# A change to a kernel

A Trainium2 kernel in raw Bass. Each change is traced through the code before it is run; then its result is given, and at the end why.

## The inputs

The reference program's inputs, by name, type and shape:

~~~text
L0_attn_x: float32 [8, 256, 128]
L0_attn_Wq: float32 [128, 128]
L0_attn_bq: float32 [128]
L0_attn_Wk: float32 [128, 128]
L0_attn_Wv: float32 [128, 128]
L0_attn_Wo: float32 [128, 128]
L0_attn_bo: float32 [128]
L0_ffn_router_W: float32 [2, 128, 6]
L0_ffn_router_b: float32 [2, 6]
L0_ffn_gate_bias: float32 [2, 6]
L0_ffn_exp_Wup: float32 [6, 128, 128]
L0_ffn_exp_bup: float32 [6, 128]
L0_ffn_exp_Wg: float32 [6, 128, 128]
L0_ffn_exp_bg: float32 [6, 128]
L0_ffn_exp_Wdown: float32 [6, 128, 128]
L0_ffn_exp_bdown: float32 [6, 128]
L0_ffn_share_Wup: float32 [128, 256]
L0_ffn_share_bup: float32 [256]
L0_ffn_share_Wg: float32 [128, 128]
L0_ffn_share_bg: float32 [128]
L0_ffn_share_Wdown: float32 [128, 128]
L0_ffn_share_bdown: float32 [128]
L0_ffn_norm_w: float32 [2, 128]
~~~

## The kernel

This version passes the check below. Parts that the changes do not touch are left out, as marked.

~~~python
from contextlib import ExitStack
import concourse.bass as bass
from concourse import mybir
F32 = mybir.dt.float32
F32R = mybir.dt.float32r
BF16 = mybir.dt.bfloat16
ALU = mybir.AluOpType
ACT = mybir.ActivationFunctionType
AX = mybir.AxisListType
P = 128
B, S, D = 8, 256, 128
H, HD = 16, 8
TB = S // P
NT = B * TB
GT = 4
NG = NT // GT
GW = GT * P
U = 4
HU = H // U
NBANK = 3 * U
# ... lines 21 to 26 stand in the diff
NS = 2
N = E + NS
FF_EPS = 1e-6
ROUTER_STEPS = 14
ROUTER_FIRST = 5
def program(nc, x, Wq, bq, Wk, Wv, Wo, bo, router_W, router_b, gate_bias, exp_Wup, exp_bup, exp_Wg, exp_bg,
            exp_Wdown, exp_bdown, share_Wup, share_bup, share_Wg, share_bg, share_Wdown, share_bdown, norm_w,
            ident_c, causal_c, alibi_c, unit_c, before_c, out):
    ctx = ExitStack()
    with ctx:
        def sb(name, shape, dt=F32):
            return ctx.enter_context(nc.sbuf_tensor(name, shape, dt))
        def sem(name):
            return ctx.enter_context(nc.semaphore(name))
        banks = ctx.enter_context(nc.psum_tensor("banks", [P, 8, 512], F32))
        ident = sb("ident", [P, P])
        ident_bf = sb("ident_bf", [P, P], BF16)
        causal = sb("causal", [P, P])
        step = sb("step", [1, 2])
        causal_bf = sb("causal_bf", [P, 4, P], BF16)
        w_in = sb("w_in", [P, 3, P])
        wqs = sb("wqs", [P, P])
        w_hi = sb("w_hi", [P, 3, P], F32R)
        w_lo = sb("w_lo", [P, 3, P], F32R)
        wo = sb("wo", [P, P])
        bo_all = sb("bo_all", [P, P])
        bq_row = sb("bq_row", [1, P])
        bq_perm = sb("bq_perm", [1, P])
        scale_one = sb("scale_one", [1, 1])
        bq_col = sb("bq_col", [P, 1])
        minus_half = sb("minus_half", [P, GT])
        x_sb = sb("x_sb", [P, NT, D])
        xb_sb = sb("xb_sb", [P, NT, D])
        v_sb = sb("v_sb", [P, NT, D])
# ... lines 61 to 63 left out
        q_hi = sb("q_hi", [P, 2, GW], F32R)
        q_lo = sb("q_lo", [P, 2, GW], F32R)
        k_hi = sb("k_hi", [P, 2, GW], F32R)
        k_lo = sb("k_lo", [P, 2, GW], F32R)
        up_w = sb("up_w", [P, N, P])
        gate_w = sb("gate_w", [P, E + 1, P])
        up_t = sb("up_t", [P, N, P])
        down_w = sb("down_w", [P, E + 1, P])
        up_hi = sb("up_hi", [P, N, P], F32R)
        up_lo = sb("up_lo", [P, N, P], F32R)
        gate_hi = sb("gate_hi", [P, N, P], F32R)
        gate_lo = sb("gate_lo", [P, N, P], F32R)
        down_b = sb("down_b", [2 * E + 1, P])
        b_rows = sb("b_rows", [2 * E + NS + 1, P])
        b_cols = sb("b_cols", [P, 2 * E + NS + 1])
        gate_b = sb("gate_b", [P, N])
        unit_rows = sb("unit_rows", [2 * E, E * P])
        unit_rows_r = sb("unit_rows_r", [2 * E, E, P], F32R)
        before = sb("before", [P, E * E])
        rout_w = sb("rout_w", [P, C, E])
        rout_hi = sb("rout_hi", [P, C, E], F32R)
        rout_lo = sb("rout_lo", [P, C, E], F32R)
        rout_b = sb("rout_b", [P, C, E])
        rout_gb = sb("rout_gb", [P, C, E])
        norm_all = sb("norm_all", [P, C, D])
        attention = ExitStack()
        def sba(name, shape, dt=F32):
            return attention.enter_context(nc.sbuf_tensor(name, shape, dt))
        q_st = [sba(f"q_st{p}", [P, H, S], F32R) for p in range(2)]
        k_st = [sba(f"k_st{p}", [P, H, S], F32R) for p in range(2)]
# ... lines 94 to 134 left out
        w_t = [sb(f"w_t{q}", [2 * E + 1, GW], F32R) for q in range(2)]
# ... lines 136 to 140 left out
        var2 = sb("var2", [P, GT])
        rstd2 = sb("rstd2", [P, GT])
        q_rows = nc.dram_tensor("q_rows", [3, HD * H, B * S], F32, kind="Internal").ap()
        const_rows = nc.dram_tensor("const_rows", [4 + 2 * H, H, S], F32, kind="Internal").ap()
# ... lines 145 to 151 stand in the diff
        bq_made = sem("bq_made")
        bq_ready = sem("bq_ready")
        ones_ready = sem("ones_ready")
        xb_ready = sem("xb_ready")
        st_zero = sem("st_zero")
        const_copied = sem("const_copied")
        const_in = sem("const_in")
        xT_done = sem("xT_done")
        xhi_done = sem("xhi_done")
        xlo_done = sem("xlo_done")
        qkv_done = sem("qkv_done")
        qkh_done = sem("qkh_done")
        qkl_done = sem("qkl_done")
        v_copied = sem("v_copied")
        rows_out = [sem(f"rows_out{g}") for g in range(NG)]
        st_in = [[sem(f"st_in{p}{u}") for u in range(U)] for p in range(2)]
# ... lines 168 to 173 left out
        m_in = [[sem(f"m_in{p}{u}") for u in range(U)] for p in range(2)]
# ... lines 175 to 179 left out
        v_const = sem("v_const")
# ... lines 181 to 195 left out
        fw_in = sem("fw_in")
        upT_done = sem("upT_done")
        upT_copied = sem("upT_copied")
        wg_made = sem("wg_made")
        fw_hi = sem("fw_hi")
        fw_lo = sem("fw_lo")
        bcol_done = sem("bcol_done")
        bcol_copied = sem("bcol_copied")
        bg_made = sem("bg_made")
        gb_ready = sem("gb_ready")
        rw_split = sem("rw_split")
# ... lines 207 to 237 left out
        def wait(eng, s, value):
            if not isinstance(value, int) or value > 0:
                eng.wait_ge(s, value)
# ... lines 241 to 250 left out
        max_bank = [banks[:, 0, :], banks[:, 1, :]]
        exp_bank0 = banks[:, 2:4, :].rearrange("p a c -> p (a c)")
        exp_bank1 = banks[:, 4, :]
        av_bank = [banks[:, 5, 0:S], banks[:, 6, 0:S]]
        misc = banks[:, 7, :]
# ... lines 256 to 261 stand in the diff
            return E + u if u < NS else u - NS
        block = ctx.enter_context(nc.Block())
# ... lines 264 to 312 stand in the diff
                        sp.wait_ge(st_done, 8 * (2 * pair + p - 2) + 2 * u + 2)
                        stacks_in(2 * pair + p, p, u)
            out_tiles = out.rearrange("b (u p) d -> p (b u) d", p=P)
            with sp.Fori(0, NG // 2) as pair:
                for q in range(2):
                    sp.wait_ge(o_ready, 2 * pair + q + 1)
                    sp.dma_start(out_tiles[:, bass.ds((2 * pair + q) * GT, GT), :], xb_sb[:, bass.ds((2 * pair + q) * GT, GT), :]).then_inc(out_done[q], 16)
            for q in range(2):
                sp.wait_ge(out_done[q], 16 * (NG // 2))
# ... lines 322 to 344 stand in the diff
            def causal_select(n, r, half):
                pool.wait_ge(exp_done, 2 * n + half + 1)
                wait(pool, step_done, 2 * n + half)
                pool.tensor_tensor(step[:, 1:2], step[:, 0:1], step[:, 0:1], ALU.mult).then_inc(step_done, 1)
                v = probs[r][:, half * HU * S:half * HU * S + HU * (P if half else S)].rearrange("p (h q) -> p h q", h=HU)[:, :, 0:P]
                pool.affine_select(out=v, in_=v, compare_op=ALU.is_ge, fill=0.0, base=0,
                                   pattern=[[0, HU], [1, P]], channel_multiplier=-1).then_inc(sel_done, 1)
            def rstd(b):
                pool.wait_ge(var1_done, b + 1)
                pool.tensor_tensor(rstd1[:], var1[:], minus_half[:, 0:TB], ALU.pow).then_inc(rstd1_done, 1)
            def batch(b, p, first, last):
                for u in range(U):
                    for half in range(2):
                        causal_select(4 * b + u, u % 2, half)
                    if u == 1 and not last:
                        stage_v(b + 1, 1 - p)
                if not first:
# ... lines 362 to 367 stand in the diff
                batch(2 * pair + 1, 1, False, False)
                batch(2 * pair + 2, 0, False, False)
            batch(B - 1, 1, False, True)
            rstd(B - 1)
            def stage_x(group, q):
                pool.tensor_copy(x_in[q][:], x1[:, bass.ds(group * GT, GT), :]).then_inc(xin_ready, 1)
            def power(dst, src, produced, count, done):
                wait_from_1(pool, produced, count)
                pool.tensor_tensor(dst[:], src[:], minus_half[:], ALU.pow).then_inc(done, 1)
# ... lines 377 to 384 left out
            with pool.Fori(0, NG // 2) as pair:
# ... lines 386 to 390 left out
                for n, (s, q, rnd) in enumerate(steps):
                    wait_from_1(pool, hid_done, N * s + NS)
                    pool.tensor_tensor(hid_sum[:], hid_s[0][:], hid_s[1][:], ALU.add).then_inc(hsum_done, 1)
                    for e in range(E):
                        wait_from_1(pool, silu_done, N * s + NS + e + 1)
                        wait_from_1(pool, wb_copied, E * s + e + 1)
                        if e >= 2:
                            wait_from_1(pool, hid_done, N * s + NS + e - 1)
                        pool.tensor_tensor(silu_w[e % 2][:], silu[e % 2][:], wb_sb[e % 2][:], ALU.mult).then_inc(silu_w_done, 1)
                        if e == 0 and n:
                            rms(s - 1)
                        if e == 4 and n and steps[n - 1][2] == C - 1:
                            rstd_end(steps[n - 1][1])
                        if e == 5 and n in (1, 2):
                            stage_x((2 * pair + 1 + n) % NG, n - 1)
                rms(4 * pair + 3)
                rstd_end(1)
# ... lines 408 to 451 stand in the diff
                    if not half:
                        wait_from_1(act, av_done, n - 1)
                    act.activation(probs[r][:, lo:lo + w], bank, ACT.Exp).then_inc(exp_done, 1)
            def copy_av(b, p, u):
# ... lines 456 to 459 left out
                act.copy(o_t[p][:, u, :], av_bank[u % 2]).then_inc(ot_copied, 1)
            def m_rows_in(b, p, before):
                act.wait_ge(mT_done, b + 1)
                for u in range(U):
                    wait(act, m_in[1 - p][u], 16 * before)
                act.copy(m_rows[:], misc[0:2 * H, 0:S]).then_inc(mT_copied, 1)
                act.wait_ge(mT_copied, b + 1)
                wait(act, st_done, 8 * (b - 1))
                for u in range(U):
                    act.dma_start(q_st[p][ROWS_MAX:ROWS_EXP, HU * u:HU * (u + 1), :].bitcast(F32),
                                  m_rows[:].bitcast(F32).rearrange("r (o t) -> r o t", o=1).broadcast_to((2 * H, HU, S))).then_inc(m_in[p][u], 16)
# ... lines 471 to 482 left out
                if not last:
                    m_rows_in(b + 1, 1 - p, nth)
            def copy_onT(b):
                wait_from_1(act, onT_done, b + 1)
# ... lines 487 to 492 stand in the diff
                batch(2 * pair + 2, 0, pair + 2, False, False)
            batch(B - 1, 1, B // 2, False, True)
            copy_av(B - 1, 1, 3)
            copy_onT(B - 1)
            def high_part(s, q):
                act.wait_ge(fT_done, s + 1)
                act.copy(f_hi[q][:], fT_bank).then_inc(fhi_done, 1)
# ... lines 500 to 502 left out
            def weights_t(s, q):
                act.wait_ge(wT_done, s + 1)
                act.copy(w_t[q][0:2 * E, :], wT_bank).then_inc(wT_copied, 1)
# ... lines 506 to 514 left out
            with act.Fori(0, NG // 2) as pair:
                for n, (s, q, rnd) in enumerate(steps_of(pair)):
                    for u in range(N):
                        r = u % 2
                        if u >= NS:
                            e = u - NS
# ... lines 521 to 523 left out
                            act.copy(wb_sb[r][:], wb_bank).then_inc(wb_copied, 1)
                        act.wait_ge(gate_done, N * s + u + 1)
                        if u == 1:
                            wait_from_1(act, silu_w_done, E * s)
                        elif NS <= u < NS + 2:
                            wait_from_1(act, hid_done, N * s + u - 1)
                        act.activation(silu[r][:], gate_bank, ACT.Silu, bias=gate_b[:, weights_of(u):weights_of(u) + 1]).then_inc(silu_done, 1)
# ... lines 531 to 535 left out
                            squares_of(s - 1, 1 - q)
                        if u == 5:
                            high_part(s + 1, 1 - q)
                squares_of(4 * pair + 3, 1)
# ... lines 540 to 554 stand in the diff
                return w if n == 2 else w.rearrange("p (d h) -> p d h", h=H)
            for n in range(3):
                src = wqs[:] if n == 0 else w_in[:, n, :]
# ... lines 558 to 588 stand in the diff
                if k == 0:
                    wait(dve, m_lo, b)
                if part == 0:
                    dst, heads = m_neg[:, 0, HU * u:HU * u + HU], HU
                else:
                    h0 = HU * u + 2 * (part - 1)
                    dst, heads = m_neg[:, 1, h0:h0 + 2], 2
                dve.tensor_reduce(dst, max_bank[k % 2].rearrange("p (h k) -> p h k", h=heads), AX.X, ALU.max, negate=True).then_inc(max_done, 1)
            def split_m(b):
                dve.wait_ge(max_done, NBANK * (b + 1))
                wait(dve, mT_done, b)
                dve.tensor_copy(m_split[:, :, 0:H], m_neg[:]).then_inc(m_hi, 1)
                dve.wait_ge(m_hi, b + 1)
                dve.tensor_tensor(m_split[:, :, H:2 * H], m_neg[:], m_split[:, :, 0:H].bitcast(F32), ALU.subtract).then_inc(m_lo, 1)
            def normalise(b, t):
                wait_from_1(dve, oT_done, 2 * b + t + 1)
                o = misc.rearrange("p (h c) -> p h c", h=H)
# ... lines 606 to 610 left out
                dve.tensor_tensor(o_norm[:, t, :].rearrange("p (h d) -> p h d", h=H), o[:, :, 0:HD],
                                  den_inv[:].rearrange("p (h o) -> p h o", o=1).broadcast_to((P, H, HD)), ALU.mult).then_inc(norm_done, 1)
            def residual(b):
                wait_from_1(dve, proj_done, b + 1)
                wait_from_1(dve, x1_done, b)
                dve.tensor_tensor(res1[:], misc[:, 0:S].rearrange("p (t d) -> p t d", t=TB), xb_sb[:, bass.ds(b * TB, TB), :], ALU.add).then_inc(res1_done, 1)
            def moments(b):
                wait_from_1(dve, res1_done, b + 1)
# ... lines 619 to 625 stand in the diff
                last.then_inc(mv1_done, 1)
                dve.wait_ge(mv1_done, b + 1)
                wait_from_1(dve, rstd1_done, b)
                dve.tensor_scalar(var1[:], mv1[:, :, 1], LN_EPS, None, ALU.add).then_inc(var1_done, 1)
            def layernorm(b):
                wait_from_1(dve, rstd1_done, b + 1)
                for t in range(TB):
                    last = dve.tensor_scalar(x1[:, bass.ds(b * TB + t, 1), :].rearrange("p o d -> p (o d)"), res1[:, t, :], mv1[:, t, 0:1], rstd1[:, t:t + 1], ALU.subtract, ALU.mult)
                last.then_inc(x1_done, 1)
            def batch(b, first, last):
                for k in range(NBANK):
# ... lines 637 to 641 left out
                    residual(b - 1)
                if not last:
                    split_m(b + 1)
# ... lines 645 to 654 stand in the diff
            batch(B - 1, False, True)
            normalise(B - 1, 0)
            normalise(B - 1, 1)
# ... lines 658 to 660 left out
            def low_part(s, q):
                dve.wait_ge(fhi_done, s + 1)
                dve.tensor_tensor(f_lo[q][:], fT_bank, f_hi[q][:].bitcast(F32), ALU.subtract).then_inc(flo_done, 1)
            def over_tiles(row):
                return row.rearrange("p (o e) -> p o e", o=1).broadcast_to((P, GT, E))
            def route(s, rnd, parts):
# ... lines 667 to 673 left out
                if 0 in parts:
# ... lines 675 to 702 left out
            def weigh(s):
                dve.wait_ge(tanh_done, s + 1)
                dve.scalar_tensor_tensor(out=w_tok[:], in0=g_tanh[:], scalar=1.0, in1=half_sel[:], op0=ALU.add, op1=ALU.mult).then_inc(rt, 1)
# ... lines 706 to 708 left out
                dve.tensor_tensor(w_tok_s[:, :, E:2 * E], w_tok[:], w_tok_s[:, :, 0:E].bitcast(F32), ALU.subtract).then_inc(rt, 1)
            def unit(s, u):
                e = weights_of(u)
                up_b = b_cols[:, e:e + 1] if e < E else b_cols[:, E + e:E + e + 1]
                if u < NS:
                    wait_from_1(dve, silu_done, N * s + u + 1)
                    dst, factor = hid_s[u], silu[u]
                else:
# ... lines 717 to 719 left out
                    dst, factor = hid_w[e % 2], silu_w[e % 2]
                dve.wait_ge(up_done, N * s + u + 1)
                dve.scalar_tensor_tensor(out=dst[:], in0=up_bank, scalar=up_b, in1=factor[:], op0=ALU.add, op1=ALU.mult).then_inc(hid_done, 1)
            def add_residual(s, g, q, rnd):
                wait_from_1(dve, down_done, (E + 1) * (s + 1))
                src = x1[:, bass.ds(g * GT, GT), :] if rnd == 0 else y_out[q][:]
                dve.tensor_tensor(y_sum[q][:], down_bank[q].rearrange("p (t d) -> p t d", t=GT), src, ALU.add).then_inc(ysum_done, 1)
            def mean_square(s):
                dve.wait_ge(ssq_done, s + 1)
                dve.tensor_scalar(ms[:], ssq[:], 1.0 / D, FF_EPS, ALU.mult, ALU.add).then_inc(ms_done, 1)
            def rms_norm(s, q, rnd):
                dve.wait_ge(rms_done, s + 1)
                dst = y_out[q] if rnd == 0 else y_end[q]
                for t in range(GT):
                    last = dve.scalar_tensor_tensor(out=dst[:, t, :], in0=y_sum[q][:, t, :], scalar=rms_inv[:, t:t + 1], in1=norm_all[:, rnd, :], op0=ALU.mult, op1=ALU.mult)
                last.then_inc(y_done, 1)
            def end_residual(s, g, q):
                dve.wait_ge(y_done, s + 1)
                dve.tensor_tensor(x_end[q][:], x1[:, bass.ds(g * GT, GT), :], y_end[q][:], ALU.add).then_inc(xend_done, 1)
            def end_moments(g, q):
                wait_from_1(dve, xend_done, g + 1)
# ... lines 741 to 747 stand in the diff
                last.then_inc(mv2_done, 1)
                dve.wait_ge(mv2_done, g + 1)
                dve.tensor_scalar(var2[:], mv2[:, :, 1], LN_EPS, None, ALU.add).then_inc(var2_done, 1)
            def end_norm(g, q):
                dve.wait_ge(rstd2_done, g + 1)
                for t in range(GT):
                    last = dve.tensor_scalar(xb_sb[:, bass.ds(g * GT + t, 1), :].rearrange("p o d -> p (o d)"), x_end[q][:, t, :], mv2[:, t, 0:1], rstd2[:, t:t + 1], ALU.subtract, ALU.mult)
# ... lines 755 to 757 left out
            with dve.Fori(0, NG // 2) as pair:
                steps = steps_of(pair)
                def behind(n, u):
# ... lines 761 to 768 left out
                    if rnd == C - 1:
# ... lines 770 to 775 left out
                for n, (s, q, rnd) in enumerate(steps):
                    next_rnd = rnd if q == 0 else 1 - rnd
                    for u in range(N):
# ... lines 779 to 786 left out
                            route(s + 1, next_rnd, (u - 6,))
                for u in range(N):
                    behind(3, u)
# ... lines 790 to 801 stand in the diff
                wait(pe, xlo_done, g - 1)
# ... lines 803 to 824 stand in the diff
                    pe.wait_ge(st_in[p][u], 32 * nth)
                wait(pe, max_done, NBANK * b + k - 1)
                bank = max_bank[k % 2]
                if part == 0:
                    heads, width, keys, q0 = HU, P, P, 0
                else:
                    heads, width, keys, q0 = 2, S, S, P
                pe.matmul(bank.rearrange("p (h k) -> p h k", h=heads)[:, :, width - P:width], ident_bf[:], causal_bf[:, 0:heads, :],
                          start=True, stop=False, skip_group_check=True)
                for j in range(heads):
                    h = HU * u + 2 * max(part - 1, 0) + j
                    last = pe.matmul(bank[:, width * j:width * (j + 1)], q_st[p][0:ROWS_MAX, h, q0:q0 + P], k_st[p][0:ROWS_MAX, h, 0:keys],
                                     start=False, stop=True, skip_group_check=True)
                last.then_inc(s_done, 1)
            def scores_for_exp(b, p, nth, u):
                n = 4 * b + u
                pe.wait_ge(m_in[p][u], 16 * nth)
                wait(pe, exp_done, 2 * n - 1)
                for j in range(HU):
                    h = HU * u + j
                    last = pe.matmul(exp_bank0[:, S * j:S * j + S], k_st[p][0:ROWS_EXP, h, 0:P], q_st[p][0:ROWS_EXP, h, :])
                last.then_inc(st_done, 1)
                wait(pe, exp_done, 2 * n)
# ... lines 848 to 851 left out
            def product_with_v(b, p, u):
# ... lines 853 to 856 left out
                wait(pe, ot_copied, n - 1)
# ... lines 858 to 866 left out
            def transpose_m(b):
                pe.wait_ge(m_lo, b + 1)
                wait_from_1(pe, res1_done, b - 1)
                for t in range(TB):
                    last = pe.transpose(misc[0:2 * H, P * t:P * t + P], m_split[:, t, :].bitcast(F32), ident[:])
                last.then_inc(mT_done, 1)
# ... lines 873 to 892 left out
            def batch(b, p, nth, first, last):
# ... lines 894 to 917 left out
                maxima(11)
                scores_for_exp(b, p, nth, 3)
                product_with_v(b, p, 2)
# ... lines 921 to 932 stand in the diff
                    e = 4 * half + n
                    last = pe.matmul(banks[:, 5 + half, P * n:P * n + P], up_t[:, e, :], gate_w[:, min(e, E), :])
                last.then_inc(wg_made, 1)
# ... lines 936 to 953 stand in the diff
                batch(2 * pair + 2, 0, pair + 2, False, False)
            batch(B - 1, 1, B // 2, False, True)
            transpose_o(B - 1, 1, 0)
# ... lines 957 to 959 left out
            def three_passes(bank, w_h, w_l, q, done):
                for k, (w, f) in enumerate(((w_h, f_hi), (w_h, f_lo), (w_l, f_hi))):
                    last = pe.matmul(bank, w, f[q][:], start=(k == 0), stop=(k == 2))
                last.then_inc(done, 1)
            def transposes(s, q, src, produced, count):
                pe.wait_ge(produced, count)
                wait_from_1(pe, flo_done, s)
                for t in range(GT):
                    last = pe.transpose(fT_bank[:, P * t:P * t + P], src[:, t, :], ident[:])
# ... lines 969 to 991 left out
            def gate(s, q, u):
                wait_from_1(pe, silu_done, N * s + u)
                three_passes(gate_bank, gate_hi[:, weights_of(u), :], gate_lo[:, weights_of(u), :], q, gate_done)
            gate(0, 0, 0)
            with pe.Fori(0, NG // 2) as pair:
                def up(s, q, u):
                    wait_from_1(pe, hid_done, N * s + u)
                    three_passes(up_bank, up_hi[:, weights_of(u), :], up_lo[:, weights_of(u), :], q, up_done)
                def expert_weights(s, q, e):
                    wait_from_1(pe, wb_copied, E * s + e)
                    pe.matmul(wb_bank, unit_rows_r[:, e, :], w_t[q][0:2 * E, :]).then_inc(wb_done, 1)
                def down_expert(s, q, e):
                    wait_from_1(pe, hid_done, N * s + NS + e + 1)
                    down(s, q, hid_w[e % 2], down_w[:, e, :], False, e == E - 1).then_inc(down_done, 1)
                for n, (s, q, rnd) in enumerate(steps_of(pair)):
                    for u in range(N):
# ... lines 1008 to 1024 left out
                        elif u == 2:
                            pe.wait_ge(hsum_done, s + 1)
                            down(s, q, hid_sum, down_w[:, E, :], False, False).then_inc(down_done, 1)
# ... lines 1028 to 1043 left out
def constants():
    import numpy as np
    ident = np.eye(P, dtype=np.float32)
    causal = np.where(np.arange(P)[None, :] > np.arange(P)[:, None], np.float32(-1e30), np.float32(0)).astype(np.float32)
# ... lines 1048 to 1057 left out
    before = np.zeros((P, E, E), np.float32)
# ... lines 1059 to 1076 left out
~~~

## The check

Each version is built for the chip and then run in the instruction-level simulator with its race detector on. The run must end, and the outputs must be finite and agree with the reference within bounds. A version can fail by a data race, a semaphore race, a deadlock, NaN or inf, wrong values, a read of memory that it has not written, or a refusal by the build. The simulator fills memory that was never written with NaN and refuses most reads of bytes that still belong to an earlier tile.

## Change 1, to the kernel above

~~~diff
--- before.py
+++ after.py
@@ -21,6 +21,7 @@
 ROWS_QK = 3 * HD
 ROWS_MAX = 96
 ROWS_EXP = 128
+ROWS_OUT = 16 * 4
 QSCALE = float(HD) ** -0.5
 LN_EPS = 1e-5
 C, E, TOPK = 2, 6, 2
@@ -145,7 +146,11 @@
         k_rows = nc.dram_tensor("k_rows", [3, HD * H, B * S], F32, kind="Internal").ap()
         x_loaded = [sem(f"x_loaded{g}") for g in range(NG)]
         w_loaded = sem("w_loaded")
-        c_loaded = sem("c_loaded")
+        ident_loaded = sem("ident_loaded")
+        bq_loaded = sem("bq_loaded")
+        causal_loaded = sem("causal_loaded")
+        o_loaded = sem("o_loaded")
+        wq_scaled = sem("wq_scaled")
         cast_done = sem("cast_done")
         w_split = sem("w_split")
         bq_cols = sem("bq_cols")
@@ -256,6 +261,8 @@
         gate_bank, up_bank, wb_bank, fT_bank = (banks[:, n, :] for n in range(4))
         rout_bank, wT_bank = banks[:, 4, 0:GT * E], banks[0:2 * E, 5, :]
         down_bank = [banks[:, 6, :], banks[:, 7, :]]
+        def qkv_banks(g):
+            return (2, 3, 4) if g % 2 == 0 else (5, 6, 7)
         def steps_of(pair):
             return [(4 * pair + n, n % 2, n // 2) for n in range(4)]
         def weights_of(u):
@@ -264,49 +271,46 @@
         @block.sync
         def _(sp):
             x_tiles = x.rearrange("b (u p) d -> p (b u) d", p=P)
-            for g in range(NG):
+            def load_x(g):
                 sp.dma_start(x_sb[:, GT * g:GT * g + GT, :], x_tiles[:, GT * g:GT * g + GT, :]).then_inc(x_loaded[g], 16)
-            sp.dma_start(bo_all[:], bo.rearrange("(o d) -> o d", o=1).broadcast_to((P, D))).then_inc(c_loaded, 16)
-            sp.dma_start(wo[:], Wo).then_inc(c_loaded, 16)
-            sp.dma_start(up_w[:, 0:E, :], exp_Wup.rearrange("e h i -> h e i")).then_inc(fw_in, 16)
-            sp.dma_start(up_w[:, E:N, :], share_Wup.rearrange("h (s i) -> h s i", s=NS)).then_inc(fw_in, 16)
-            sp.dma_start(gate_w[:, 0:E, :], exp_Wg.rearrange("e h i -> h e i")).then_inc(fw_in, 16)
-            sp.dma_start(gate_w[:, E, :], share_Wg).then_inc(fw_in, 16)
-            sp.dma_start(down_w[:, 0:E, :], exp_Wdown.rearrange("e h i -> h e i")).then_inc(fw_in, 16)
-            sp.dma_start(down_w[:, E, :], share_Wdown).then_inc(fw_in, 16)
-            for n in range(2):
-                sp.dma_start(down_b[E * n:E * n + E, :], exp_bdown).then_inc(fw_in, 16)
-            sp.dma_start(down_b[2 * E:2 * E + 1, :], share_bdown.rearrange("(o d) -> o d", o=1)).then_inc(fw_in, 16)
-            sp.dma_start(b_rows[0:E, :], exp_bup).then_inc(fw_in, 16)
-            sp.dma_start(b_rows[E:2 * E, :], exp_bg).then_inc(fw_in, 16)
-            sp.dma_start(b_rows[2 * E:2 * E + NS, :], share_bup.rearrange("(s d) -> s d", s=NS)).then_inc(fw_in, 16)
-            sp.dma_start(b_rows[2 * E + NS:2 * E + NS + 1, :], share_bg.rearrange("(o d) -> o d", o=1)).then_inc(fw_in, 16)
-            sp.dma_start(unit_rows[:], unit_c).then_inc(fw_in, 16)
-            sp.dma_start(before[:], before_c).then_inc(fw_in, 16)
-            sp.dma_start(rout_w[:], router_W.rearrange("c h e -> h c e")).then_inc(fw_in, 16)
-            for dst, src in ((rout_b, router_b), (rout_gb, gate_bias), (norm_all, norm_w)):
-                sp.dma_start(dst[:], src.rearrange("(o c) e -> o c e", o=1).broadcast_to((P, C, src.shape[1]))).then_inc(fw_in, 16)
+            load_x(0)
+            load_x(1)
+            sp.dma_start(const_rows, alibi_c).then_inc(const_copied, 16)
+            load_x(2)
+            load_x(3)
+            sp.dma_start(bo_all[:], bo.rearrange("(o d) -> o d", o=1).broadcast_to((P, D))).then_inc(o_loaded, 16)
+            sp.dma_start(wo[:], Wo).then_inc(o_loaded, 16)
+            def const_rows_in(p):
+                sp.wait_ge(st_zero, 2 * p + 2)
+                sp.dma_start(k_st[p][24:26, :, :].bitcast(F32), const_rows[0:2]).then_inc(const_in, 16)
+                sp.dma_start(q_st[p][24:26, :, :].bitcast(F32), const_rows[2:4]).then_inc(const_in, 16)
+                sp.dma_start(k_st[p][ROWS_MAX:ROWS_EXP, :, :].bitcast(F32), const_rows[4:4 + 2 * H]).then_inc(const_in, 16)
             def rows_to_dram(g):
                 sp.wait_ge(qkh_done, 2 * g + 2)
                 sp.wait_ge(qkl_done, 2 * g + 2)
-                for dst, parts in ((q_rows, (q_hi, q_hi, q_lo)), (k_rows, (k_hi, k_lo, k_hi))):
-                    for n, part in enumerate(parts):
-                        sp.dma_start(dst[n, :, g * GW:(g + 1) * GW], part[:, g % 2, :].bitcast(F32)).then_inc(rows_out[g], 16)
+                for dst, part, n, copies in ((q_rows, q_hi, 0, 2), (q_rows, q_lo, 2, 1), (k_rows, k_lo, 0, 1), (k_rows, k_hi, 1, 2)):
+                    sp.dma_start(dst[n:n + copies, :, g * GW:(g + 1) * GW].rearrange("n r t -> r n t"),
+                                 part[:, g % 2, :].bitcast(F32).rearrange("r (o t) -> r o t", o=1).broadcast_to((P, copies, GW))
+                                 ).then_inc(rows_out[g], 16)
             def stacks_in(b, p, u):
                 for dst, src in ((q_st, q_rows), (k_st, k_rows)):
                     sp.dma_start(dst[p][0:24, HU * u:HU * (u + 1), :].bitcast(F32),
                                  src[:, :, bass.ds(b * S, S)].rearrange("n (d h) t -> (n d) h t", h=H)[:, HU * u:HU * (u + 1), :]
                                  ).then_inc(st_in[p][u], 16)
+            sp.wait_ge(const_copied, 16)
+            const_rows_in(0)
             rows_to_dram(0)
-            sp.wait_ge(rows_out[0], 96)
-            sp.wait_ge(st_zero, 4)
-            for b in range(2):
-                for u in range(U):
-                    stacks_in(b, b, u)
-            for g in range(1, NG):
+            sp.wait_ge(rows_out[0], ROWS_OUT)
+            for u in range(U):
+                stacks_in(0, 0, u)
+            rows_to_dram(1)
+            const_rows_in(1)
+            for u in range(U):
+                stacks_in(1, 1, u)
+            for g in range(2, NG):
                 rows_to_dram(g)
             for g in range(1, NG):
-                sp.wait_ge(rows_out[g], 96)
+                sp.wait_ge(rows_out[g], ROWS_OUT)
             with sp.Fori(1, B // 2) as pair:
                 for p in range(2):
                     for u in range(U):
@@ -322,23 +326,17 @@
         @block.gpsimd
         def _(pool):
             start_from_1(pool, "pool")
-            for st in (q_st[0], k_st[0]):
-                pool.memset(st[:].bitcast(F32), 0.0).then_inc(st_zero, 1)
+            pool.memset(scale_one[:], QSCALE).then_inc(ones_ready, 1)
+            pool.memset(step[:], 1.0).then_inc(ones_ready, 1)
+            pool.memset(minus_half[:], -0.5).then_inc(ones_ready, 1)
             for p in range(2):
+                for st in (q_st[p], k_st[p]):
+                    pool.memset(st[:].bitcast(F32), 0.0).then_inc(st_zero, 1)
                 pool.memset(v_st[p][:], 0.0).then_inc(v_const, 1)
-            pool.wait_ge(v_const, 2)
-            for p in range(2):
+                pool.wait_ge(v_const, 2 * p + 1)
                 pool.memset(v_st[p][:, :, :, HD:HD + 1], 1.0).then_inc(v_const, 1)
-            pool.memset(minus_half[:], -0.5).then_inc(ones_ready, 1)
-            pool.memset(step[:], 1.0).then_inc(ones_ready, 1)
-            pool.wait_ge(ones_ready, 2)
-            pool.memset(scale_one[:], QSCALE).then_inc(ones_ready, 1)
+            pool.wait_ge(ones_ready, 3)
             pool.wait_ge(v_const, 4)
-            pool.wait_ge(c_loaded, 16 * 5)
-            for g in range(NG):
-                pool.wait_ge(x_loaded[g], 16)
-                pool.tensor_tensor(xb_sb[:, GT * g:GT * g + GT, :], x_sb[:, GT * g:GT * g + GT, :],
-                                   bo_all[:].rearrange("p (o d) -> p o d", o=1).broadcast_to((P, GT, D)), ALU.add).then_inc(xb_ready, 1)
             def stage_v(b, p):
                 wait_from_1(pool, av_done, 4 * (b - 1))
                 pool.tensor_copy(v_st[p][:, :, :, 0:HD], v_sb[:, bass.ds(b * TB, TB), :].rearrange("p t (h d) -> p t h d", h=H)).then_inc(v_ready, 1)
@@ -362,6 +360,29 @@
                     rstd(b - 1)
             pool.wait_ge(v_copied, 1)
             stage_v(0, 0)
+            pool.dma_start(up_w[:, 0:E, :], exp_Wup.rearrange("e h i -> h e i")).then_inc(fw_in, 16)
+            pool.dma_start(up_w[:, E:N, :], share_Wup.rearrange("h (s i) -> h s i", s=NS)).then_inc(fw_in, 16)
+            pool.dma_start(gate_w[:, 0:E, :], exp_Wg.rearrange("e h i -> h e i")).then_inc(fw_in, 16)
+            pool.dma_start(gate_w[:, E, :], share_Wg).then_inc(fw_in, 16)
+            pool.dma_start(down_w[:, 0:E, :], exp_Wdown.rearrange("e h i -> h e i")).then_inc(fw_in, 16)
+            pool.dma_start(down_w[:, E, :], share_Wdown).then_inc(fw_in, 16)
+            for n in range(2):
+                pool.dma_start(down_b[E * n:E * n + E, :], exp_bdown).then_inc(fw_in, 16)
+            pool.dma_start(down_b[2 * E:2 * E + 1, :], share_bdown.rearrange("(o d) -> o d", o=1)).then_inc(fw_in, 16)
+            pool.dma_start(b_rows[0:E, :], exp_bup).then_inc(fw_in, 16)
+            pool.dma_start(b_rows[E:2 * E, :], exp_bg).then_inc(fw_in, 16)
+            pool.dma_start(b_rows[2 * E:2 * E + NS, :], share_bup.rearrange("(s d) -> s d", s=NS)).then_inc(fw_in, 16)
+            pool.dma_start(b_rows[2 * E + NS:2 * E + NS + 1, :], share_bg.rearrange("(o d) -> o d", o=1)).then_inc(fw_in, 16)
+            pool.dma_start(unit_rows[:], unit_c).then_inc(fw_in, 16)
+            pool.dma_start(before[:], before_c).then_inc(fw_in, 16)
+            pool.dma_start(rout_w[:], router_W.rearrange("c h e -> h c e")).then_inc(fw_in, 16)
+            for dst, src in ((rout_b, router_b), (rout_gb, gate_bias), (norm_all, norm_w)):
+                pool.dma_start(dst[:], src.rearrange("(o c) e -> o c e", o=1).broadcast_to((P, C, src.shape[1]))).then_inc(fw_in, 16)
+            pool.wait_ge(o_loaded, 32)
+            for g in range(NG):
+                pool.wait_ge(x_loaded[g], 16)
+                pool.tensor_tensor(xb_sb[:, GT * g:GT * g + GT, :], x_sb[:, GT * g:GT * g + GT, :],
+                                   bo_all[:].rearrange("p (o d) -> p o d", o=1).broadcast_to((P, GT, D)), ALU.add).then_inc(xb_ready, 1)
             pool.wait_ge(v_copied, NG)
             batch(0, 0, True, False)
             with pool.Fori(0, B // 2 - 1) as pair:
@@ -408,44 +429,28 @@
         @block.scalar
         def _(act):
             start_from_1(act, "act")
+            act.dma_start(ident[:], ident_c).then_inc(ident_loaded, 16)
+            act.dma_start(bq_row[:], bq.rearrange("(o d) -> o d", o=1)).then_inc(bq_loaded, 16)
             for n, w in enumerate((Wq, Wk, Wv)):
                 act.dma_start(w_in[:, n, :], w).then_inc(w_loaded, 16)
-            act.dma_start(ident[:], ident_c).then_inc(c_loaded, 16)
-            act.dma_start(causal[:], causal_c).then_inc(c_loaded, 16)
-            act.dma_start(bq_row[:], bq.rearrange("(o d) -> o d", o=1)).then_inc(c_loaded, 16)
-            act.dma_start(const_rows, alibi_c).then_inc(const_copied, 16)
-            act.wait_ge(bq_made, 1)
-            act.copy(bq_col[:], banks[:, 7, 0:1]).then_inc(bq_ready, 1)
-            act.wait_ge(bq_ready, 1)
+            act.dma_start(causal[:], causal_c).then_inc(causal_loaded, 16)
             for g in range(NG):
+                q_bank, k_bank, v_bank = (banks[:, n, :] for n in qkv_banks(g))
                 act.wait_ge(xT_done, g + 1)
                 wait(act, qkv_done, 3 * (g - 1))
                 act.copy(xT_hi[:, g % 2, :], banks[:, g % 2, :]).then_inc(xhi_done, 1)
+                if g == 0:
+                    act.wait_ge(bq_made, 1)
+                    act.copy(bq_col[:], banks[:, 7, 0:1]).then_inc(bq_ready, 1)
+                    act.wait_ge(bq_ready, 1)
                 if g >= 2:
-                    act.wait_ge(rows_out[g - 2], 96)
+                    act.wait_ge(rows_out[g - 2], ROWS_OUT)
                 act.wait_ge(qkv_done, 3 * g + 1)
-                act.activation(q_hi[:, g % 2, :], banks[:, 2, :], ACT.Identity, bias=bq_col[:]).then_inc(qkh_done, 1)
+                act.activation(q_hi[:, g % 2, :], q_bank, ACT.Identity, bias=bq_col[:]).then_inc(qkh_done, 1)
                 act.wait_ge(qkv_done, 3 * g + 2)
-                act.copy(k_hi[:, g % 2, :], banks[:, 3, :]).then_inc(qkh_done, 1)
+                act.copy(k_hi[:, g % 2, :], k_bank).then_inc(qkh_done, 1)
                 act.wait_ge(qkv_done, 3 * g + 3)
-                act.copy(v_sb[:, GT * g:GT * g + GT, :].rearrange("p t d -> p (t d)"), banks[:, 4, :]).then_inc(v_copied, 1)
-                if g == 0:
-                    act.wait_ge(const_copied, 16)
-                    act.wait_ge(st_zero, 4)
-                    for p in range(2):
-                        act.dma_start(k_st[p][24:26, :, :].bitcast(F32), const_rows[0:2]).then_inc(const_in, 16)
-                        act.dma_start(q_st[p][24:26, :, :].bitcast(F32), const_rows[2:4]).then_inc(const_in, 16)
-                        act.dma_start(k_st[p][ROWS_MAX:ROWS_EXP, :, :].bitcast(F32), const_rows[4:4 + 2 * H]).then_inc(const_in, 16)
-            for half in range(2):
-                act.wait_ge(upT_done, half + 1)
-                act.copy(up_t[:, 4 * half:4 * half + 4, :].rearrange("p n i -> p (n i)"), banks[:, 5 + half, :]).then_inc(upT_copied, 1)
-            act.wait_ge(bcol_done, 1)
-            act.copy(b_cols[:], banks[:, 7, 0:2 * E + NS + 1]).then_inc(bcol_copied, 1)
-            act.wait_ge(fw_in, 16 * 19)
-            act.copy(up_hi[:], up_w[:]).then_inc(fw_hi, 1)
-            for half in range(2):
-                act.wait_ge(wg_made, half + 1)
-                act.copy(gate_hi[:, 4 * half:4 * half + 4, :].rearrange("p n i -> p (n i)"), banks[:, 5 + half, :]).then_inc(fw_hi, 1)
+                act.copy(v_sb[:, GT * g:GT * g + GT, :].rearrange("p t d -> p (t d)"), v_bank).then_inc(v_copied, 1)
             def exps(n, r):
                 for half, bank, lo, w in ((0, exp_bank0, 0, HU * S), (1, exp_bank1, HU * S, HU * P)):
                     act.wait_ge(st_done, 2 * n + half + 1)
@@ -487,6 +492,16 @@
                 wait_from_1(act, proj_done, b)
                 act.copy(o_norm_t[:], misc[:, 0:S]).then_inc(onT_copied, 1)
             m_rows_in(0, 0, 0)
+            for half in range(2):
+                act.wait_ge(upT_done, half + 1)
+                act.copy(up_t[:, 4 * half:4 * half + 4, :].rearrange("p n i -> p (n i)"), banks[:, 5 + half, :]).then_inc(upT_copied, 1)
+            act.wait_ge(bcol_done, 1)
+            act.copy(b_cols[:], banks[:, 4, 0:2 * E + NS + 1]).then_inc(bcol_copied, 1)
+            act.wait_ge(fw_in, 16 * 19)
+            act.copy(up_hi[:], up_w[:]).then_inc(fw_hi, 1)
+            for half in range(2):
+                act.wait_ge(wg_made, half + 1)
+                act.copy(gate_hi[:, 4 * half:4 * half + 4, :].rearrange("p n i -> p (n i)"), banks[:, 5 + half, :]).then_inc(fw_hi, 1)
             batch(0, 0, 1, True, False)
             with act.Fori(0, B // 2 - 1) as pair:
                 batch(2 * pair + 1, 1, pair + 1, False, False)
@@ -540,15 +555,11 @@
         @block.vector
         def _(dve):
             start_from_1(dve, "dve")
-            for st in (q_st[1], k_st[1]):
-                dve.memset(st[:].bitcast(F32), 0.0).then_inc(st_zero, 1)
-            dve.wait_ge(c_loaded, 16 * 5)
+            dve.wait_ge(bq_loaded, 16)
             dve.tensor_copy(bq_perm[:].rearrange("o (d h) -> o d h", h=H), bq_row[:].rearrange("o (h d) -> o d h", h=H)).then_inc(bq_cols, 1)
-            dve.tensor_copy(ident_bf[:], ident[:]).then_inc(cast_done, 1)
-            dve.tensor_copy(causal_bf[:], causal[:].rearrange("p (o d) -> p o d", o=1).broadcast_to((P, 4, P))).then_inc(cast_done, 1)
             dve.wait_ge(w_loaded, 48)
-            dve.tensor_scalar(wqs[:], w_in[:, 0, :], QSCALE, None, ALU.mult).then_inc(cast_done, 1)
-            dve.wait_ge(cast_done, 3)
+            dve.tensor_scalar(wqs[:], w_in[:, 0, :], QSCALE, None, ALU.mult).then_inc(wq_scaled, 1)
+            dve.wait_ge(wq_scaled, 1)
             def cols(w, n):
                 return w if n == 2 else w.rearrange("p (h d) -> p d h", h=H)
             def as_cols(w, n):
@@ -558,31 +569,23 @@
                 dve.tensor_copy(as_cols(w_hi[:, n, :], n), cols(src, n)).then_inc(w_split, 1)
                 dve.wait_ge(w_split, 2 * n + 1)
                 dve.tensor_tensor(as_cols(w_lo[:, n, :], n), cols(src, n), as_cols(w_hi[:, n, :].bitcast(F32), n), ALU.subtract).then_inc(w_split, 1)
-            dve.wait_ge(bq_ready, 1)
             for g in range(NG):
+                q_bank, k_bank, _ = (banks[:, n, :] for n in qkv_banks(g))
                 dve.wait_ge(xhi_done, g + 1)
                 dve.tensor_tensor(xT_lo[:, g % 2, :], banks[:, g % 2, :], xT_hi[:, g % 2, :].bitcast(F32), ALU.subtract).then_inc(xlo_done, 1)
+                if g == 0:
+                    dve.wait_ge(bq_ready, 1)
                 dve.wait_ge(qkh_done, 2 * g + 1)
                 if g >= 2:
-                    dve.wait_ge(rows_out[g - 2], 96)
-                dve.scalar_tensor_tensor(out=q_lo[:, g % 2, :], in0=banks[:, 2, :], scalar=bq_col[:], in1=q_hi[:, g % 2, :].bitcast(F32),
+                    dve.wait_ge(rows_out[g - 2], ROWS_OUT)
+                dve.scalar_tensor_tensor(out=q_lo[:, g % 2, :], in0=q_bank, scalar=bq_col[:], in1=q_hi[:, g % 2, :].bitcast(F32),
                                          op0=ALU.add, op1=ALU.subtract).then_inc(qkl_done, 1)
                 dve.wait_ge(qkh_done, 2 * g + 2)
-                dve.tensor_tensor(k_lo[:, g % 2, :], banks[:, 3, :], k_hi[:, g % 2, :].bitcast(F32), ALU.subtract).then_inc(qkl_done, 1)
-            dve.wait_ge(fw_in, 16 * 19)
-            dve.tensor_copy(unit_rows_r[:], unit_rows[:].rearrange("p (e i) -> p e i", e=E)).then_inc(rw_split, 1)
-            dve.tensor_copy(rout_hi[:], rout_w[:]).then_inc(rw_split, 1)
-            dve.wait_ge(rw_split, 2)
-            dve.tensor_tensor(rout_lo[:], rout_w[:], rout_hi[:].bitcast(F32), ALU.subtract).then_inc(rw_split, 1)
-            dve.wait_ge(fw_hi, 1)
-            dve.tensor_tensor(up_lo[:], up_w[:], up_hi[:].bitcast(F32), ALU.subtract).then_inc(fw_lo, 1)
-            for half in range(2):
-                dve.wait_ge(fw_hi, 2 + half)
-                dve.tensor_tensor(gate_lo[:, 4 * half:4 * half + 4, :].rearrange("p n i -> p (n i)"), banks[:, 5 + half, :],
-                                  gate_hi[:, 4 * half:4 * half + 4, :].rearrange("p n i -> p (n i)").bitcast(F32), ALU.subtract).then_inc(fw_lo, 1)
-            dve.wait_ge(bg_made, 1)
-            dve.tensor_tensor(gate_b[:, 0:E], banks[:, 7, 0:E], b_cols[:, E:2 * E], ALU.add).then_inc(gb_ready, 1)
-            dve.tensor_scalar(gate_b[:, E:N], banks[:, 7, E:N], b_cols[:, 2 * E + NS:2 * E + NS + 1], None, ALU.add).then_inc(gb_ready, 1)
+                dve.tensor_tensor(k_lo[:, g % 2, :], k_bank, k_hi[:, g % 2, :].bitcast(F32), ALU.subtract).then_inc(qkl_done, 1)
+            dve.wait_ge(ident_loaded, 16)
+            dve.tensor_copy(ident_bf[:], ident[:]).then_inc(cast_done, 1)
+            dve.wait_ge(causal_loaded, 16)
+            dve.tensor_copy(causal_bf[:], causal[:].rearrange("p (o d) -> p o d", o=1).broadcast_to((P, 4, P))).then_inc(cast_done, 1)
             def maxima(b, k):
                 u, part = divmod(k, 3)
                 dve.wait_ge(s_done, NBANK * b + k + 1)
@@ -619,7 +622,7 @@
                 for t in range(TB):
                     last = dve.bn_stats(stats1[:, t, :], res1[:, t, :])
                 last.then_inc(bn1_done, 1)
-                dve.wait_ge(cast_done, 3)
+                dve.wait_ge(cast_done, 2)
                 dve.wait_ge(bn1_done, b + 1)
                 for t in range(TB):
                     last = dve.bn_aggr(mv1[:, t, :], stats1[:, t, :])
@@ -645,10 +648,24 @@
                 if not first:
                     moments(b - 1)
                     layernorm(b - 1)
-            dve.wait_ge(xb_ready, NG)
             for k in range(NBANK):
                 maxima(0, k)
             split_m(0)
+            dve.wait_ge(fw_in, 16 * 19)
+            dve.tensor_copy(unit_rows_r[:], unit_rows[:].rearrange("p (e i) -> p e i", e=E)).then_inc(rw_split, 1)
+            dve.tensor_copy(rout_hi[:], rout_w[:]).then_inc(rw_split, 1)
+            dve.wait_ge(rw_split, 2)
+            dve.tensor_tensor(rout_lo[:], rout_w[:], rout_hi[:].bitcast(F32), ALU.subtract).then_inc(rw_split, 1)
+            dve.wait_ge(fw_hi, 1)
+            dve.tensor_tensor(up_lo[:], up_w[:], up_hi[:].bitcast(F32), ALU.subtract).then_inc(fw_lo, 1)
+            for half in range(2):
+                dve.wait_ge(fw_hi, 2 + half)
+                dve.tensor_tensor(gate_lo[:, 4 * half:4 * half + 4, :].rearrange("p n i -> p (n i)"), banks[:, 5 + half, :],
+                                  gate_hi[:, 4 * half:4 * half + 4, :].rearrange("p n i -> p (n i)").bitcast(F32), ALU.subtract).then_inc(fw_lo, 1)
+            dve.wait_ge(bg_made, 1)
+            dve.tensor_tensor(gate_b[:, 0:E], banks[:, 4, 0:E], b_cols[:, E:2 * E], ALU.add).then_inc(gb_ready, 1)
+            dve.tensor_scalar(gate_b[:, E:N], banks[:, 4, E:N], b_cols[:, 2 * E + NS:2 * E + NS + 1], None, ALU.add).then_inc(gb_ready, 1)
+            dve.wait_ge(xb_ready, NG)
             batch(0, True, False)
             with dve.Fori(1, B - 1) as b:
                 batch(b, False, False)
@@ -741,7 +758,7 @@
                 for t in range(GT):
                     last = dve.bn_stats(stats2[:, t, :], x_end[q][:, t, :])
                 last.then_inc(bn2_done, 1)
-                dve.wait_ge(cast_done, 3)
+                dve.wait_ge(cast_done, 2)
                 wait_from_1(dve, bn2_done, g + 1)
                 for t in range(GT):
                     last = dve.bn_aggr(mv2[:, t, :], stats2[:, t, :])
@@ -790,12 +807,6 @@
         @block.tensor
         def _(pe):
             start_from_1(pe, "pe")
-            pe.wait_ge(c_loaded, 16 * 5)
-            pe.wait_ge(ones_ready, 3)
-            pe.wait_ge(bq_cols, 1)
-            pe.matmul(banks[:, 7, 0:1], bq_perm[:], scale_one[:]).then_inc(bq_made, 1)
-            pe.wait_ge(bq_ready, 1)
-            pe.wait_ge(w_split, 6)
             PASSES = ((w_hi, xT_hi), (w_hi, xT_lo), (w_lo, xT_hi))
             def transpose_x(g):
                 pe.wait_ge(x_loaded[g], 16)
@@ -803,22 +814,30 @@
                 for t in range(GT):
                     last = pe.transpose(banks[:, g % 2, P * t:P * t + P], x_sb[:, GT * g + t, :], ident[:])
                 last.then_inc(xT_done, 1)
+            pe.wait_ge(ident_loaded, 16)
             transpose_x(0)
+            pe.wait_ge(ones_ready, 1)
+            pe.wait_ge(bq_cols, 1)
+            pe.matmul(banks[:, 7, 0:1], bq_perm[:], scale_one[:]).then_inc(bq_made, 1)
+            transpose_x(1)
+            pe.wait_ge(w_split, 6)
+            pe.wait_ge(bq_ready, 1)
             for g in range(NG):
-                if g + 1 < NG:
-                    transpose_x(g + 1)
+                q_bank, k_bank, v_bank = qkv_banks(g)
                 pe.wait_ge(xhi_done, g + 1)
                 pe.wait_ge(xlo_done, g + 1)
-                for n in range(2):
-                    wait(pe, qkl_done, 2 * (g - 1) + n + 1)
+                for n, bank in enumerate((q_bank, k_bank)):
+                    wait(pe, qkl_done, 2 * (g - 2) + n + 1)
                     for k, (w, xt) in enumerate(PASSES):
-                        last = pe.matmul(banks[:, 2 + n, :], w[:, n, :], xt[:, g % 2, :], start=(k == 0), stop=(k == 2))
+                        last = pe.matmul(banks[:, bank, :], w[:, n, :], xt[:, g % 2, :], start=(k == 0), stop=(k == 2))
                     last.then_inc(qkv_done, 1)
-                wait(pe, v_copied, g)
+                wait(pe, v_copied, g - 1)
                 for t in range(GT):
                     for k, (w, xt) in enumerate(PASSES):
-                        last = pe.matmul(banks[:, 4, P * t:P * t + P], xt[:, g % 2, P * t:P * t + P], w[:, 2, :], start=(k == 0), stop=(k == 2))
+                        last = pe.matmul(banks[:, v_bank, P * t:P * t + P], xt[:, g % 2, P * t:P * t + P], w[:, 2, :], start=(k == 0), stop=(k == 2))
                 last.then_inc(qkv_done, 1)
+                if g + 2 < NG:
+                    transpose_x(g + 2)
             def scores_for_max(b, p, nth, k):
                 u, part = divmod(k, 3)
                 if part == 0:
@@ -921,12 +940,20 @@
                 if not last:
                     transpose_m(b + 1)
                 product_with_v(b, p, 3)
+            pe.wait_ge(cast_done, 2)
+            pe.wait_ge(const_in, 16 * 3)
+            pe.wait_ge(xlo_done, NG)
+            pe.wait_ge(qkl_done, 2 * NG)
+            pe.wait_ge(v_copied, NG)
+            for k in range(NBANK):
+                scores_for_max(0, 0, 1, k)
+            transpose_m(0)
             pe.wait_ge(fw_in, 16 * 19)
             for half in range(2):
                 for n in range(4):
                     last = pe.transpose(banks[:, 5 + half, P * n:P * n + P], up_w[:, 4 * half + n, :], ident[:])
                 last.then_inc(upT_done, 1)
-            pe.transpose(banks[:, 7, 0:2 * E + NS + 1], b_rows[:], ident[0:2 * E + NS + 1, 0:2 * E + NS + 1]).then_inc(bcol_done, 1)
+            pe.transpose(banks[:, 4, 0:2 * E + NS + 1], b_rows[:], ident[0:2 * E + NS + 1, 0:2 * E + NS + 1]).then_inc(bcol_done, 1)
             for half in range(2):
                 pe.wait_ge(upT_copied, half + 1)
                 for n in range(4):
@@ -936,18 +963,12 @@
             pe.wait_ge(bcol_copied, 1)
             for e in range(N):
                 col = e if e < E else E + e
-                last = pe.matmul(banks[:, 7, e:e + 1], gate_w[:, min(e, E), :], b_cols[:, col:col + 1])
+                last = pe.matmul(banks[:, 4, e:e + 1], gate_w[:, min(e, E), :], b_cols[:, col:col + 1])
             last.then_inc(bg_made, 1)
+            pe.wait_ge(const_in, 16 * 6)
             pe.wait_ge(fw_lo, 3)
             pe.wait_ge(gb_ready, 2)
-            pe.wait_ge(rw_split, 3)
-            pe.wait_ge(const_in, 16 * 6)
-            pe.wait_ge(xlo_done, NG)
-            pe.wait_ge(qkl_done, 2 * NG)
-            pe.wait_ge(v_copied, NG)
-            for k in range(NBANK):
-                scores_for_max(0, 0, 1, k)
-            transpose_m(0)
+            pe.wait_ge(o_loaded, 32)
             batch(0, 0, 1, True, False)
             with pe.Fori(0, B // 2 - 1) as pair:
                 batch(2 * pair + 1, 1, pair + 1, False, False)
~~~

### Trace

1. Hunks in order.
- Constants: `ROWS_OUT` = 64 replaces 96.
- Semaphores: `c_loaded` splits into `ident_loaded`, `bq_loaded`, `causal_loaded`, `o_loaded`; `wq_scaled` is new.
- `qkv_banks(g)`: banks 2,3,4 for even g, 5,6,7 for odd g.
- SP: x loads interleaved with `const_rows`; `const_rows_in(p)` moves here from ACT; row stores become four broadcast DMAs; `stacks_in` is split between p = 0 and p = 1.
- Pool: memsets reordered, all `st_zero` on Pool; the 19 `fw_in` loads and the `xb_sb` adds move behind `stage_v(0, 0)`.
- ACT: loads reordered, bias copy inside g = 0, new banks, weight copies after `m_rows_in(0, 0, 0)`.
- DVE: `wqs` signals `wq_scaled`, `cast_done` total 2, weight splits after `split_m(0)`, bank 7 becomes bank 4.
- PE: x transposes two groups ahead, first maxima before weight preparation, `const_in` waited at 48 and then 96.

2. Row stores. The tuples are q_hi at n=0 with 2 copies, q_lo at n=2, k_lo at n=0, k_hi at n=1 with 2 copies. That is 4 DMAs × 16 = 64 = `ROWS_OUT`. The row pairs were (q_hi,k_hi), (q_hi,k_lo), (q_lo,k_hi); they are now (q_hi,k_lo), (q_hi,k_hi), (q_lo,k_hi): the same three products in another order. All three slabs are written, both sides have shape [P, copies, GW], and the repeated element is on the source, which the Trainium skill allows for a DMA.

3. QKV banks, by hand.
- g=0: banks 2,3,4.
- g=1: banks 5,6,7. Does bank 7 still hold the bias column? PE has `pe.wait_ge(bq_ready, 1)` before the loop, and that increment comes from ACT's read of bank 7. Closed.
- g=2: banks 2,3,4 again. The waits are `qkl_done` ≥ 1 then 2, and `v_copied` ≥ 1, so group 0 has been drained. DVE's q_lo follows `qkh_done`, so ACT's reads are covered too.
- g=3: `qkl_done` ≥ 3, 4 and `v_copied` ≥ 2 cover group 1.

4. Transposes. `transpose_x(2)` comes after group 0's matmuls and holds the printed `wait(pe, xlo_done, g - 1)` = 1, so bank 0 has been read by both engines. ACT overwrites `xT_hi` slot 0 at g=2 after `qkv_done` ≥ 3, and DVE's `xT_lo` inherits that through `xhi_done`. These counts agree.

5. Could the first phase hang? PE needs `ones_ready` 1 (scale_one is now the first Pool memset) and `bq_cols` 1 from DVE, which waits only for `bq_loaded`. ACT at g=0 copies xT_hi, then waits `bq_made`, which PE issues before `transpose_x(1)`. DVE's xT_lo comes before its `bq_ready` wait. SP's `rows_to_dram(0)` needs `qkh_done` 2 and `qkl_done` 2, which group 0 supplies. ACT at g=2 needs `rows_out[0]` ≥ 64, which does not depend on g=2. Pool waits `v_copied` 1 before its loads, which need nothing from later groups. No cycle shows.

6. Pool memsets. `v_const` waits are 1 for p=0 and 3 for p=1; increments run 1, 2, 3, 4. The columns of ones follow the zeroing of the same tile. `st_zero` reaches 2 after p=0's two stacks and 4 after p=1's; SP waits exactly these. All increments come from one engine, so counts 2 and 4 have one meaning.

7. Weight preparation. Loads number 2+2+2+2+1+4+1+1+1+3 = 19, matching the 16*19 waits. Bank 4 held group 2's v; PE waits `v_copied` NG before the maxima, so the bias transpose into bank 4 is clear. Banks 5 and 6 held group 3's q and k, closed by `qkl_done` 2*NG. Bank 7 takes `transpose_m(0)` after `v_copied` NG. Batch 0 reuses banks 4 to 6 only after `fw_lo` 3 and `gb_ready` 2. The removed `rw_split` 3 wait on PE is covered, since the DVE signals the `fw_lo` and `gb_ready` increments from later instructions in a strict FIFO engine, as the Trainium skill describes its queue.

8. Split load semaphores. PE reads `ident` after `ident_loaded`; DVE reads `causal` after `causal_loaded`; `wo` is covered by `o_loaded` 32 with two DMAs; `bo_all` by Pool's same wait. `xb_sb` is guarded on DVE by `xb_ready` NG before `batch(0, True, False)`. `cast_done` has two increments and its waits are 2.

9. `const_in`. SP runs `const_rows_in(0)`: three DMAs, each `.then_inc(const_in, 16)`, 48 in all. Then come `rows_to_dram(0)`, `sp.wait_ge(rows_out[0], ROWS_OUT)`, `stacks_in(0, 0, u)`, `rows_to_dram(1)` and `const_rows_in(1)`: three more DMAs on the same semaphore, 48 more. PE waits `pe.wait_ge(const_in, 16 * 3)` before the first maxima and 16 * 6 later. Does 48 mean that p=0's three transfers have landed?

10. Test for an order. For 48 to be exact, p=1's DMAs must be issued after p=0's have completed, or after PE's wait. On SP, the waits between the two calls are `rows_out[0]`, `qkh_done` ≥ 2 and then 4, `qkl_done` ≥ 2 and then 4, and `st_zero` ≥ 4. None is an increment of `const_in`, and none comes from anything that waited on it: PE's first such wait is after the whole QKV loop. Could `rows_out[0]` imply it by queue order? No: the Trainium skill's DMA page says completion is not FIFO per issuing engine, and that two DMAs in flight sharing one semaphore can fill a count with the later one's early engine completions. So up to six transfers may be in flight, and 48 can be reached by a mix.

11. Consequence. If nothing else covers those rows, PE could then read `k_st[0][24:26]` or `q_st[0][24:26]` in `scores_for_max(0, 0, 1, 0)` before they land. In ordinary timing p=0's transfers have long finished, so values would probably be right; but the wait can be met by different increments on a legal schedule. The earlier code waited only for the total of 96, which was unambiguous. Other new partial counts do not share this: `o_loaded`, `rows_out[g]` and `fw_in` are waited at their totals.

12. Forecast. Bank rotation, row counts and the hang candidates close. The remaining fault is the 48 wait on `const_in` with a second batch of DMA increments unordered against it. A race detector should report this as a semaphore race when PE reaches that wait; a related data race on the stack rows, if nothing else covers them, would be its result and ranks behind. Passing remains possible only if the detector judges by actual arrival.

Verdict before the run: it fails with a semaphore race (chance of passing: 15 in 100).

### Result

The version failed with a semaphore race.

~~~text
SemaphoreRace: PE (I-2636) waits for semaphore $119 const_in >= 48, which can be met by SP (I-61) (incremented it to 16), SP (I-62) (incremented it to 32), SP (I-63) (incremented it to 48) and also by SP (I-86) (incremented it to 64), SP (I-87) (incremented it to 80), SP (I-88) (incremented it to 96): on hardware the wait may pass after either.
~~~

## Trying a fix

Steps 9 to 11 found this fault: PE's `const_in >= 48` can be met by the increments of SP I-61 to I-63, `const_rows_in(0)`, or by those of I-86 to I-88, `const_rows_in(1)`. A repair must order the second three behind the first three's completion.

~~~diff
--- before.py
+++ after.py
@@ -305,4 +305,5 @@
                 stacks_in(0, 0, u)
             rows_to_dram(1)
+            sp.wait_ge(const_in, 16 * 3)
             const_rows_in(1)
             for u in range(U):
~~~

SP issues the second three transfers only after the first three have brought `const_in` to 48, so PE's wait has one meaning and 96 stays the total. The new wait needs only transfers that SP has already issued, so it adds no cycle. The other partial counts come from one in-order engine each. The remaining risk is a data race that this message hid, perhaps at the moved weight preparation or the dropped `rw_split` wait. Chance of passing: 85 in 100.

The patched version passed the check.

The run confirms that the added wait orders the second three increments behind the first three's completion; it was not run on a chip. It cures the fault and gives up any overlap of the two batches. The cause's "must" is too strong: one semaphore for each `p` would serve too. The forecast's "one in-order engine each" is false: `st_in[p][u], 32 * nth` counts DMAs, kept apart by SP's `st_done` waits. No data race showed.

## Why change 1 failed

A wait for a count is safe when each increment that it does not count is ordered after the wait, or after the increments that it counts. The increments of `const_rows_in(1)` were ordered after neither, so by the message either three could meet PE's wait for 48. The Trainium skill's DMA page supports the rule for DMAs in flight that share a semaphore. The older code was protected by its single wait at the total, `16 * 6`.

Whether a chip could be harmed is open: the skill page reports stale reads where two DMAs in flight share a semaphore, and PE reads rows 24:26 of `q_st[0]` and `k_st[0]` within `0:ROWS_MAX`. But SP waits for the full `rows_out[0]` between the batches, and the page says that a semaphore increment lands only after every earlier write from its SDMA engine; if those 128-row stores use all 16 engines, the first batch has probably landed by then.

The trace in hindsight. The forecast before the first run was right, and steps 9 and 10 decided it. Step 10's "No" on queue order is firmer than the page allows for a chip: the page's example is a later DMA on one engine, while the row stores have 128 rows and probably use all 16. For the check that "No" holds, as the message shows. Step 7's argument that `rw_split` needs no wait of its own on PE rests on Vector queue order, which the skill page gives for issue; the patched version, which still omits that wait, ran clean, so the simulator raises no objection there. Its passing likewise supports, in the simulator, the bank rotation of steps 3 and 4 and the absence of a hang in step 5. The stale read of step 11 was not observed, and step 11 itself expects the values to be probably right. No run showed a second fault.

To carry over. When a wait for the full count of several DMAs is split into an earlier partial wait, check that every later increment of that semaphore is ordered after the wait or after the first batch's completion; issue order on one DMA queue does not give that.
